# A change to a kernel

A Trainium2 kernel in raw Bass. Each change is traced through the code before it is run; then its result is given, and at the end why.

## The inputs

From the reference program:

~~~python
kernel_name = 'mk_adaln_d2_jaxref_r8_f3e6c4'
~~~

The reference program's inputs, by name, type and shape:

~~~text
L0_attn_x: float32 [1, 2048, 256]
L0_attn_Wq: float32 [256, 256]
L0_attn_Wk: float32 [256, 16]
L0_attn_Wv: float32 [256, 16]
L0_attn_Wo: float32 [256, 256]
L0_attn_bo: float32 [256]
L0_ffn_gate_weight: float32 [8, 256]
L0_ffn_wi: float32 [8, 256, 1024]
L0_ffn_wo: float32 [8, 1024, 256]
L0_c: float32 [1, 256]
L0_wmod: float32 [256, 1536]
L1_attn_W_in: float32 [256, 768]
L1_attn_b_in: float32 [768]
L1_attn_W_out: float32 [256, 256]
L1_attn_b_out: float32 [256]
L1_attn_gamma: float32 [256]
L1_attn_beta: float32 [256]
L1_ffn_gate_w: float32 [8, 256]
L1_ffn_w1: float32 [8, 512, 256]
L1_ffn_w2: float32 [8, 256, 512]
L1_ffn_w3: float32 [8, 512, 256]
L1_c: float32 [1, 256]
L1_wmod: float32 [256, 1536]
~~~

## The kernel

This version passes the check below. Parts that the changes do not touch are left out, as marked.

~~~python
import concourse.bass as bass
from concourse import mybir
from contextlib import ExitStack
FP = mybir.dt.float32
BF = mybir.dt.bfloat16
U32 = mybir.dt.uint32
ALU = mybir.AluOpType
ACT = mybir.ActivationFunctionType
AX = mybir.AxisListType
P = 128
T = 2048
D = 256
NT = T // P
KH = D // P
# ... lines 15 to 17 left out
QC = 512
NC = T // QC
TQ = QC // P
# ... lines 21 to 24 left out
E = 8
F0, CAP = 1024, 320
F1 = 512
BLK = 128
NB = (2 * T + E * (BLK - 1)) // BLK
# ... lines 30 to 51 left out
        last = nc.vector.bn_stats(k.stats[:, i, :], k.x[:, i, :])
    step(last)
    for i in tiles:
        last = nc.vector.bn_aggr(k.mv[:, i, :], k.stats[:, i, :])
# ... lines 56 to 60 left out
    last = nc.vector.bn_stats(k.stats[:, i, :], k.x[:, i, :])
# ... lines 62 to 76 left out
        last = nc.vector.tensor_scalar(k.h[:, i, :], k.x[:, i, :], k.mv[:, i, 0:1], k.rstd[:, i:i + 1],
                                       ALU.subtract, ALU.mult)
# ... lines 79 to 91 left out
        last = nc.scalar.activation(k.h[:, i, :], k.x[:, i, :], ACT.Identity, bias=k.nbias[:, i:i + 1],
                                    scale=k.rstd[:, i:i + 1])
# ... lines 94 to 101 left out
    for half in range(KH):
# ... lines 103 to 113 left out
RING = 3
# ... lines 115 to 181 left out
def phase_front(nc, k, a, sem, sb):
    groups, units, chunks, pairs, halves, start, upto, entries, NPRE, per_unit = front_schedule()
    at = {e: r for r, e in enumerate(entries)}
# ... lines 185 to 191 left out
    with ctx:
        sc = [ctx.enter_context(nc.psum_tensor(f"f_s{s}", [P, 2, QC], FP)) for s in range(2)]
        ring = [ctx.enter_context(nc.psum_tensor(f"f_r{s}", [P, QC], FP)) for s in range(RING)]
# ... lines 195 to 206 left out
        hT = k.h[:, 2 * TQ:4 * TQ, :].rearrange("p i d -> p (i d)").rearrange("p (s t n) -> p s t n", s=2, t=KH)
# ... lines 208 to 224 left out
        c_in, wmod_in = sem("f_c_in"), [sem(f"f_wmod_in{n}") for n in range(2)]
# ... lines 226 to 232 left out
        tp_done, hT_ready, pj_done, part_done = sem("f_tp_done"), sem("f_hT_ready"), sem("f_pj_done"), sem("f_part_done")
# ... lines 234 to 243 left out
        def bank(r):
# ... lines 245 to 248 left out
        def _(pe):
# ... lines 250 to 252 left out
            def turn(c):
                pe.wait_ge(xh_ready, c + 1)
                if c:
                    pe.wait_ge(hT_ready, 2 * c)
                for half in range(KH):
# ... lines 258 to 260 left out
                    last.then_inc(tp_done, 1)
            def project(c, j):
                pe.wait_ge(hT_ready, 2 * c + 2)
# ... lines 264 to 276 left out
            def vals(r, c):
                free(r)
                pe.wait_ge(hT_ready, 2 * c + 2)
# ... lines 280 to 284 left out
            def mod_rows(r, n):
                free(r)
                pe.wait_ge(wmod_in[1], 16)
                for t in range(KH):
                    last = nc.tensor.matmul(bank(r)[:, 0:D], silu_c[:, t, :], wmod[:, t, D * n:D * (n + 1)],
                                            start=(t == 0), stop=(t == KH - 1))
                last.then_inc(ring_done, 1)
# ... lines 292 to 308 left out
            def first_pass(r, n):
# ... lines 310 to 316 left out
                maxima_product(bank(r)[:, 0:w], s, hs, qt, ck, w).then_inc(ring_done, 1)
# ... lines 318 to 355 left out
            def values(u):
# ... lines 357 to 371 left out
            pe.wait_ge(wmod_in[0], 16)
# ... lines 373 to 426 left out
        def _(act):
# ... lines 428 to 432 left out
            def copy_turned(c):
                if c >= 2:
                    act.wait_ge(ring_done, at[("V", c - 2)] + 1)
                for half in range(KH):
                    act.wait_ge(tp_done, 2 * c + half + 1)
                    nc.scalar.activation(hT[:, c % 2, half, :], sc[0][:, half, :], ACT.Identity,
                                         bias=modcol[:, 0, half:half + 1], scale=modcol[:, 1, half:half + 1]).then_inc(hT_ready, 1)
            def piece(c, step, j):
# ... lines 441 to 444 left out
                else:
                    if c >= 2:
                        act.wait_ge(spilled[step], 16 * (c - 1))
                    nc.scalar.copy(parts[:, c % 2, step, j, :], pj[j]).then_inc(part_done, 1)
            def copy_mod(r, n):
                act.wait_ge(ring_done, r + 1)
                nc.scalar.copy(k.mod[:, 0, n, :], bank(r)[:, 0:D]).then_inc(ring_used[r % RING], 1)
            def copy_norm(r, i):
                act.wait_ge(ring_done, r + 1)
                nc.scalar.copy(onT[:, i % 2, :, :].rearrange("p t n -> p (t n)"),
                               bank(r)[:, 0:D]).then_inc(ring_used[r % RING], 1)
# ... lines 456 to 461 left out
            def copy_out(s):
# ... lines 463 to 465 left out
                nc.scalar.copy(oT[c][:, g, :], ot[:, :]).then_inc(o_copied, 1)
# ... lines 467 to 473 left out
            for c in range(NC):
# ... lines 475 to 478 left out
                if c < BY_DVE:
                    for j in range(2):
                        act.wait_ge(rest_done, 4 * c + j + 1)
                        nc.scalar.copy(parts[:, c % 2, 1, j, :], rest[:, j, :]).then_inc(part_done, 1)
# ... lines 483 to 510 left out
        def _(dve):
# ... lines 512 to 515 left out
            def normal(c):
                dve.wait_ge(rstd1_ready, c + 1)
                if c >= 2:
                    dve.wait_ge(tp_done, 2 * (c - 1))
# ... lines 520 to 524 left out
            def copy_v(r, c):
                dve.wait_ge(ring_done, r + 1)
                nc.vector.tensor_copy(vaug[:, TQ * c:TQ * (c + 1), 0:HD],
                                      bank(r)[:, 0:TQ * HD].rearrange("p (i d) -> p i d", d=HD)).then_inc(ring_used[r % RING], 1)
# ... lines 529 to 541 left out
            def maxima(r, n):
# ... lines 543 to 550 left out
                else:
                    nc.vector.reduce_max(mpart[:, s % 2, hs, t, ck:ck + 1], bank(r)[:, 0:w], AX.X).then_inc(ring_used[r % RING], 1)
# ... lines 553 to 566 left out
            def add_out(r, i):
                dve.wait_ge(ring_done, r + 1)
                dve.wait_ge(bias_added, i // TQ + 1)
                nc.vector.tensor_tensor(k.x[:, i, :], k.x[:, i, :], bank(r)[:, 0:D], ALU.add).then_inc(ring_used[r % RING], 1)
# ... lines 571 to 626 left out
        def _(sp):
# ... lines 628 to 632 left out
            sp.dma_start(wmod[:, :, 0:2 * D], wm[:, :, 0:2 * D]).then_inc(wmod_in[0], 16)
# ... lines 634 to 639 left out
            sp.dma_start(wmod[:, :, 2 * D:MODS * D], wm[:, :, 2 * D:MODS * D]).then_inc(wmod_in[1], 16)
# ... lines 641 to 673 left out
        def _(pool):
# ... lines 675 to 683 left out
            nc.gpsimd.tensor_scalar(minus[:, 0, :], k.ident[:, :], -1.0, None, ALU.mult).then_inc(minus_set, 1)
            for n in range(1, 3):
                nc.gpsimd.tensor_scalar(minus[:, n, :], k.ident[:, :], kpart[:, n:n + 1], None, ALU.mult).then_inc(minus_set, 1)
# ... lines 687 to 734 left out
def load_weights0(sp, k, a, e, s):
    sp.dma_start(k.wi[:, s, :, :], a.L0_ffn_wi[e, :, :].rearrange("(t p) n -> p t n", p=P)).then_inc(k.w_in0[s], 16)
# ... lines 737 to 748 stand in the diff
        sp.dma_start(raw[:, 1024 * m:1024 * (m + 1)].rearrange("p (f d) -> p f d", f=F1 // P),
                     w[e, :, :].rearrange("(f p) d -> p f d", p=P)).then_inc(k.raw_in[e], 16)
# ... lines 751 to 760 stand in the diff
        else:
            src = 2048 + F1 * (j % 2) + P * (2 * half + j // 2)
# ... lines 763 to 769 stand in the diff
        in_offset=bass.IndirectOffsetOnAxis(ap=k.tok_of[:, b:b + 1], axis=0)).then_inc(k.x_in1[b % 2], 16)
def load_mix(sp, k, a):
    def load(dst, src):
        sp.dma_start(dst, src).then_inc(k.mix_in, 16)
    load(k.w_in[:, :, :], a.L1_attn_W_in.rearrange("(t p) n -> p t n", p=P))
    load(k.b_kv[:, :], a.L1_attn_b_in[D:3 * D].partition_broadcast(P))
    load(k.rot_t[:, :, :, :], a.rot_t.rearrange("(i p) s n -> p i s n", p=P))
# ... lines 777 to 781 left out
SLOT_TILES = [(0, P), (P, P), (2 * P, CAP - 2 * P)]
NS0 = E * len(SLOT_TILES)
def gather_rows0(nc, k, e):
    s = e % 2
    for r, (r0, rn) in enumerate(SLOT_TILES):
        b = len(SLOT_TILES) * e + r
        nc.gpsimd.indirect_dma_start(
            out=k.rows0[0:rn, s, r, :], out_offset=None, in_=k.h_rows,
            in_offset=bass.IndirectOffsetOnAxis(ap=k.tok0[0:rn, b:b + 1], axis=0)).then_inc(k.rows0_in[s], 16)
def phase_router0(nc, k, a, sem):
    NST = len(SLOT_TILES)
    ctx = ExitStack()
    with ctx:
        def sb(name, shape, dt=FP):
            return ctx.enter_context(nc.sbuf_tensor("r0_" + name, shape, dt))
        def psum(name, shape):
# ... lines 798 to 805 stand in the diff
        iota_hi, iota_empty, tok1 = sb("iota_hi", [P, NT]), sb("iota_empty", [P, E, NST]), sb("tok1", [P, 1])
# ... lines 807 to 813 left out
        at_pos, at_blk = sb("at_pos", [P, NT, P], BF), sb("at_blk", [P, NT, NS0], BF)
        code = sb("code", [P, NT, 5, NS0], BF)
        w_part, w_left = sb("w_part", [P, 3, NT], BF), sb("w_left", [P, 2, NT])
        inv = sb("inv", [P, 5, E, NST])
        slot, taken, row = sb("slot", [P, E, NST]), sb("taken", [P, E, NST]), sb("row", [P, E, NST])
        wmod = k.flat1[:, 8192:11264].rearrange("p (t n) -> p t n", t=KH)
# ... lines 820 to 826 stand in the diff
        rows_done, mod_ready = sem("r0_rows_done"), sem("r0_mod_ready")
        block = ctx.enter_context(nc.Block())
        @block.sync
        def _(sp):
            with nc.allow_non_contiguous_dma(reason="2048 numbers, off the critical path"):
                for t in range(KH):
                    sp.dma_start(gT[:, t, :], a.L0_ffn_gate_weight[:, P * t:P * (t + 1)].rearrange("e p -> p e")).then_inc(gate_in, 16)
            load_weights0(sp, k, a, 0, 0)
            sp.dma_start(wmod[:, :, :], a.L1_wmod.rearrange("(t p) n -> p t n", p=P)).then_inc(wmod_in, 16)
# ... lines 836 to 846 left out
        @block.tensor
# ... lines 848 to 857 stand in the diff
                    last = nc.tensor.matmul(tp[n // 2][n % 2][:, :], k.mod[:, 1, GB, P * t:P * (t + 1)],
                                            wmod[:, t, QC * n:QC * (n + 1)], start=(t == 0), stop=(t == KH - 1))
                last.then_inc(rows_done, 1)
            pe.wait_ge(gate_in, 16 * KH)
            for q in range(NC):
                pe.wait_ge(h_ready, q + 1)
                if q >= 2:
                    pe.wait_ge(hT_ready, 2 * (q - 1))
                for last in transpose_quarter(nc, k, k.h, q, tp[q % 2]):
# ... lines 867 to 882 stand in the diff
            for i in range(NT):
                if i % (NT // 2) == 0:
                    pe.wait_ge(pos_ready, i // (NT // 2) + 1)
                last = invert(pinv[:, :, :, :].rearrange("p c e r -> p (c e r)"), 0, 2, i)
            last.then_inc(tok_done, 1)
            pe.wait_ge(code_ready, 1)
            for i in range(NT):
                last = invert(pinv_w[:, 0:3 * NS0], 2, 5, i)
            last.then_inc(weight_done, 1)
        @block.scalar
        def _(act):
            def turned(q):
# ... lines 895 to 908 stand in the diff
                act.wait_ge(rows_done, n + 1)
                nc.scalar.copy(k.mod[:, 1, 2 * n:2 * n + 2, :].rearrange("p m d -> p (m d)"),
                               tp[n // 2][n % 2][:, :]).then_inc(mod_ready, 1)
        @block.vector
        def _(dve):
# ... lines 914 to 923 left out
            dve.wait_ge(log_done, NC)
# ... lines 925 to 956 left out
            for half in range(2):
                some = slice(NT // 2 * half, NT // 2 * (half + 1))
                tt(at_pos[:, some, :], bcast(iota_pos[:, :], NT // 2), last_bcast(pos[:, some], P),
                   ALU.is_equal).then_inc(pos_ready, 1)
# ... lines 961 to 965 left out
            last.then_inc(code_ready, 1)
# ... lines 967 to 988 left out
        def _(pool):
# ... lines 990 to 993 left out
            numbers(iota_b[:, :], [[1, NS0]], 0, 0)
# ... lines 995 to 997 left out
            for r in range(NST - 1):
                numbers(iota_empty[:, :, r], [[2 * P, E]], T + P * r, 1)
# ... lines 1000 to 1007 stand in the diff
    NST = len(RT)
    ctx = ExitStack()
    with ctx:
        pt = [ctx.enter_context(nc.psum_tensor(f"p5_t{t}", [P, QC], FP)) for t in range(KH)]
        ph = [ctx.enter_context(nc.psum_tensor(f"p5_h{s}", [P, QC], FP)) for s in range(2)]
        pw = [ctx.enter_context(nc.psum_tensor(f"p5_w{s}", [P, QC], FP)) for s in range(2)]
        ring = pt + ph + pw
# ... lines 1015 to 1043 left out
        def _(pe):
            def transposes(i, s):
                e = 2 * i + s
                pe.wait_ge(k.rows0_in[s], i * 16 * NST + 16 * NST)
# ... lines 1048 to 1087 left out
            for n in range(IN_TAIL):
                if n % 6 == 0:
                    pe.wait_ge(k.raw_in[n // 6], 48)
                if n >= 6:
                    pe.wait_ge(k.w_dve if n % 2 else k.w_act, (n - 6) // 2 + 1)
                turn_half(nc, k, ring[n % 6], n).then_inc(k.w_done, 1)
        @block.scalar
        def _(act):
            nc.scalar.activation(unread[:, :], k.rstd[:, 0:1], ACT.Gelu).then_inc(gelu_done, 1)
            act.sem_inc(gelu_done, 1)
            with act.Fori(0, E // 2) as i:
                for s in range(2):
# ... lines 1100 to 1102 left out
                    nc.scalar.copy(rowsT[:, s, 1, :], pt[1][:, 0:CAP]).then_inc(rowsT_ready, 1)
# ... lines 1104 to 1106 left out
            for n in range(0, IN_TAIL, 2):
                act.wait_ge(k.w_done, n + 1)
                nc.scalar.copy(half_of(k, n), ring[n % 6][:, :]).then_inc(k.w_act, 1)
        @block.vector
        def _(dve):
# ... lines 1112 to 1125 left out
            for e in range(E):
                s = e % 2
                if e >= 2:
                    dve.wait_ge(stored[s], 16 * NST * (e // 2))
                for r, (r0, rn) in enumerate(RT):
                    b = NST * e + r
# ... lines 1132 to 1135 left out
            for n in range(1, IN_TAIL, 2):
                dve.wait_ge(k.w_done, n + 1)
# ... lines 1138 to 1143 stand in the diff
                    pool.wait_ge(t_done, e + 1)
                    gather_rows0(nc, k, e + 2)
                for r, (r0, rn) in enumerate(RT):
                    b = NST * e + r
# ... lines 1148 to 1152 left out
            for s in range(2):
                pool.wait_ge(stored[s], 16 * NST * (E // 2))
def phase_router1(nc, k, a, sem):
    ctx = ExitStack()
    with ctx:
        def sb(name, shape, dt=FP):
            return ctx.enter_context(nc.sbuf_tensor("r1_" + name, shape, dt))
        def psum(name, shape):
# ... lines 1161 to 1168 stand in the diff
        best, pri, rest = sb("best", [P, NT]), sb("pri", [P, NT, E]), sb("rest", [P, NT, E])
        desc, iota_b, iota_pos = sb("desc", [P, E]), sb("iota_b", [P, NB]), sb("iota_pos", [P, BLK])
        iota_end, iota_hi, tok1 = sb("iota_end", [P, NB]), sb("iota_hi", [P, 2 * NT]), sb("tok1", [P, 1])
# ... lines 1172 to 1175 left out
        pick, slot = sb("pick", [P, 2, NT, E]), sb("slot", [P, 2 * NT])
        slot_i, blk_of, pos = sb("slot_i", [P, 2 * NT], mybir.dt.int32), sb("blk_of", [P, 2 * NT]), sb("pos", [P, 2 * NT])
        code_of = sb("code_of", [P, 2, NT, 2, NB], BF)
        cmp_b, blk_e = sb("cmp_b", [P, NB, E]), sb("blk_e", [P, NB])
        inv = sb("inv", [P, NB])
# ... lines 1181 to 1189 stand in the diff
        def _(sp):
            with nc.allow_non_contiguous_dma(reason="2048 numbers, off the critical path"):
                for t in range(KH):
                    sp.dma_start(gT[:, t, :], a.L1_ffn_gate_w[:, P * t:P * (t + 1)].rearrange("e p -> p e")).then_inc(gate_in, 16)
# ... lines 1194 to 1200 left out
            sp.wait_ge(gate_in, 16 * KH)
        @block.tensor
# ... lines 1203 to 1215 stand in the diff
                if q >= 2:
                    pe.wait_ge(hT_ready, 2 * (q - 1))
                for last in transpose_quarter(nc, k, k.h, q, tp[q % 2]):
# ... lines 1219 to 1238 stand in the diff
                                            start=(j == 0 and i == 0), stop=(j == 1 and i == NT - 1))
            last.then_inc(inv_done, 1)
        @block.scalar
# ... lines 1242 to 1266 stand in the diff
            step = stepper(dve, k.dve_step, k.dve_steps)
            tt, ts, stt = nc.vector.tensor_tensor, nc.vector.tensor_scalar, nc.vector.scalar_tensor_tensor
# ... lines 1269 to 1275 left out
            dve.wait_ge(log_done, NC)
            step(nc.vector.tensor_copy(lg[:, :, :], plog[:, :, :]))
# ... lines 1278 to 1311 left out
            step(nc.vector.reduce_sum(slot[:, :], pick[:, :, :, :].rearrange("p j i e -> p (j i) e"), AX.X))
            step(nc.vector.tensor_copy(slot_i[:, :], slot[:, :]))
            step(ts(slot_i[:, :], slot_i[:, :], 7, None, ALU.arith_shift_right))
            step(nc.vector.tensor_copy(blk_of[:, :], slot_i[:, :]))
            step(stt(pos[:, :], blk_of[:, :], -float(BLK), slot[:, :], ALU.mult, ALU.add))
            step(tt(at_blk[:, :, :, :].rearrange("p j i b -> p (j i) b"), bcast(iota_b[:, :], 2 * NT),
                    last_bcast(blk_of[:, :], NB), ALU.is_equal))
            flat4 = "p j i b -> p (j i) b"
            step(ts(code_of[:, :, :, 0, :].rearrange(flat4), at_blk[:, :, :, :].rearrange(flat4), tok1[:, 0:1], None, ALU.mult))
            tt(code_of[:, :, :, 1, :].rearrange(flat4), at_blk[:, :, :, :].rearrange(flat4), last_bcast(iota_hi[:, :], NB),
# ... lines 1322 to 1328 stand in the diff
            step(nc.vector.tensor_copy(k.block_expert[:, :], blk_e[:, :]))
            dve.wait_ge(inv_done, 1)
            step(nc.vector.tensor_copy(inv[:, :], pinv[:, 0:NB]))
            step(stt(k.slot1[:, :], pinv[:, NB:2 * NB], float(P), inv[:, :], ALU.mult, ALU.add))
            ts(k.tok_of[:, :], k.slot1[:, :], -1.0, 0.0, ALU.add, ALU.max).then_inc(tok_ready, 1)
        @block.gpsimd
        def _(pool):
# ... lines 1336 to 1339 left out
            numbers(iota_b[:, :], [[1, NB]], 0, 0)
            numbers(iota_pos[:, :], [[1, BLK]], 0, 0)
            numbers(iota_end[:, :], [[BLK, NB]], 0, 0)
            numbers(iota_hi[:, :].rearrange("p (j i) -> p j i", j=2), [[0, 2], [1, NT]], 0, 0)
            numbers(tok1[:, :], [[0, 1]], 1, 1)
# ... lines 1345 to 1352 stand in the diff
        def sb(name, shape, dt=FP):
            return ctx.enter_context(nc.sbuf_tensor("m_" + name, shape, dt))
        def ps(name, shape):
            return ctx.enter_context(nc.psum_tensor("m_" + name, shape, FP))
# ... lines 1357 to 1365 stand in the diff
        w_in, w_out, b_kv, b_out, bq, rot_t = k.w_in, k.w_out, k.b_kv, k.b_out, k.bq, k.rot_t
# ... lines 1367 to 1370 left out
        b_part, b_rest = sb("b_part", [P, 2 * D], BF), sb("b_rest", [P, 2 * D])
        share = sb("share", [P, P], BF)
# ... lines 1373 to 1400 left out
        tp_done, xnT_ready = sem("m_tp_done"), sem("m_xnT_ready")
        k_done, v_done, vals_ready = sem("m_k_done"), sem("m_v_done"), sem("m_vals_ready")
# ... lines 1403 to 1412 left out
        def _(sp):
# ... lines 1414 to 1425 stand in the diff
            nc.gpsimd.memset(share[:, :], 1.0 / 64).then_inc(share_set, 1)
            pool.wait_ge(share_set, 1)
            nc.gpsimd.memset(share[64:P, :], 1.0 / 32).then_inc(share_set, 1)
# ... lines 1429 to 1434 left out
            def turn_products(i):
                pool.wait_ge(prod_ready, i + 1)
                nc.gpsimd.tensor_tensor(prods[:, i, 2:4, :], prods[:, i, 0::3, :], rot_t[:, i, :, :],
# ... lines 1438 to 1474 left out
        def _(dve):
# ... lines 1476 to 1489 left out
            def products(i):
                keys, values = pk[i % 2][:, :], vals[:, i % 2, :]
# ... lines 1492 to 1498 stand in the diff
                kp = keys[:, 0:R2].rearrange("p (n two) -> p n two", two=2)
                vp = values[:, 0:R2].rearrange("p (n two) -> p n two", two=2)
# ... lines 1501 to 1504 left out
            step(nc.vector.tensor_copy(b_part[:, :], b_kv[:, :]))
            step(tt(b_rest[64:P, :], b_kv[64:P, :], b_part[64:P, :], ALU.subtract))
            step(nc.vector.tensor_copy(b_part[64:P, :], b_rest[64:P, :]))
            step(tt(b_rest[96:P, :], b_rest[96:P, :], b_part[96:P, :], ALU.subtract))
            nc.vector.tensor_copy(b_part[96:P, :], b_rest[96:P, :]).then_inc(bpart_ready, 1)
# ... lines 1510 to 1575 left out
            dve.wait_ge(rstd3_ready, NC)
        @block.scalar
# ... lines 1578 to 1584 stand in the diff
                ln_normal(nc, act, inner, q, bias2_ready, normal_h)
            def turned(q):
                for half in range(KH):
                    act.wait_ge(tp_done, 2 * q + half + 1)
                    nc.scalar.activation(xnT[:, half, QC * q:QC * (q + 1)], tp[half][:, :], ACT.Identity,
                                         bias=k.beta[:, half:half + 1], scale=k.gamma[:, half:half + 1]).then_inc(xnT_ready, 1)
            def squares(i):
                for s in range(2):
# ... lines 1593 to 1595 left out
                    else:
                        act.wait_ge(vals_ready, i + 1)
# ... lines 1598 to 1603 left out
            nc.scalar.copy(wqT[:, :, :].rearrange("p t n -> p (t n)"), pwc[:, :]).then_inc(wqT_ready, 1)
# ... lines 1605 to 1609 left out
            for n in range(AT_START - 2, AT_START):
                keep_half(n)
            nested(0)
            turned(0)
            outer(3)
            nested(1)
            for q in range(NC):
                squares(TQ * q)
                squares(TQ * q + 1)
                if q + 1 < NC:
                    turned(q + 1)
                squares(TQ * q + 2)
# ... lines 1622 to 1631 stand in the diff
            pe.wait_ge(weights_in, 16 * MIX_LOADS)
            for m in range(KH):
                for t in range(KH):
                    last = nc.tensor.transpose(pwc[:, D * m + P * t:D * m + P * (t + 1)],
                                               w_in[:, t, P * m:P * (m + 1)], k.ident[:, :])
            last.then_inc(q_done, 1)
            for n in range(IN_TAIL, AT_START):
                if n % 6 == 0:
                    pe.wait_ge(k.raw_in[n // 6], 48)
                if n >= IN_TAIL + 2:
                    pe.wait_ge(k.w_act, n - 1 - BY_DVE0)
                turn_half(nc, k, ring[n % 2], n).then_inc(k.w_done, 1)
            def turn(q):
# ... lines 1645 to 1647 left out
                for last in transpose_quarter(nc, k, xn, q, tp):
                    last.then_inc(tp_done, 1)
            def keys_values(i):
                pe.wait_ge(xnT_ready, 2 * (i // TQ) + 2)
# ... lines 1652 to 1660 stand in the diff
                pe.wait_ge(trig_ready, TQ * (q + 1))
                pe.wait_ge(w_ready, q + 1)
                pe.wait_ge(k.w_act, AT_START - BY_DVE0)
                for j in range(TQ):
                    last = nc.tensor.matmul(pA[32 * j:32 * (j + 1), :], w_tok[:, TQ * q + j, :],
# ... lines 1666 to 1672 left out
            for q in range(NC):
# ... lines 1674 to 1678 left out
                if q >= 2:
                    sum_products(q - 2)
# ... lines 1681 to 1690 stand in the diff
                    last = nc.tensor.matmul(pwc[:, D * t:D * (t + 1)], wqT[:, m, P * t:P * (t + 1)], w_sc[:, m, :],
                                            start=(m == 0), stop=(m == KH - 1))
            last.then_inc(wc_done, 1)
# ... lines 1694 to 1699 stand in the diff
            for i in range(NT):
                if i >= 2:
                    pe.wait_ge(y_used, i - 1)
                for t in range(KH):
# ... lines 1704 to 1715 stand in the diff
    with ctx:
# ... lines 1717 to 1719 left out
        py = [ctx.enter_context(nc.psum_tensor(f"e1_y{s}", [P, D], FP)) for s in range(2)]
        pw = ctx.enter_context(nc.psum_tensor("e1_w", [P, 3, NB], FP))
        w_row = ctx.enter_context(nc.sbuf_tensor("w_row", [P, NB], FP))
        w_part = ctx.enter_context(nc.sbuf_tensor("w_part", [P, NB], FP))
        w_done = sem("e1_w_done")
        written = sem("e1_written")
        xb, x_in = k.xb, k.x_in1
        def small(name, shape, dt=FP):
            return ctx.enter_context(nc.sbuf_tensor("e1_" + name, shape, dt))
# ... lines 1729 to 1756 left out
        def _(pe):
# ... lines 1758 to 1797 left out
            def slot_weights():
# ... lines 1799 to 1804 left out
                last.then_inc(w_done, 1)
# ... lines 1806 to 1818 left out
        def _(act):
            def rows(i, s):
                b = 2 * i + s
                act.wait_ge(t_done, b + 1)
                nc.scalar.copy(xT[:, s, :, :], px[:, :, :]).then_inc(xT_ready, 1)
# ... lines 1824 to 1829 left out
            def gate_weights(i, s):
                e = act.value_load(k.block_expert[0:1, bass.ds(2 * i + s, 1)], min_val=0, max_val=E - 1)
                nc.scalar.copy(wg[:, s, :], k.w1T[:, e, 0, :]).then_inc(wg_ready, 1)
# ... lines 1833 to 1850 left out
        def _(dve):
# ... lines 1852 to 1896 left out
            def slot_weights():
                dve.wait_ge(w_done, 1)
# ... lines 1899 to 1927 left out
        def _(pool):
# ... lines 1929 to 1935 left out
                    out=k.sum1, out_offset=bass.IndirectOffsetOnAxis(ap=k.row_of[:, b:b + 1], axis=0),
                    in_=y[:, s, :], in_offset=None, compute_op=ALU.add).then_inc(stored[s], 16)
# ... lines 1938 to 1943 stand in the diff
            pool.wait_ge(stored[0], 16 * (PAIRS + 1))
# ... lines 1945 to 1971 left out
    a.rot_t = aps["rot_t"]
    return a
def build(nc, a, out, upto=99):
    ctx = ExitStack()
    with ctx:
        def sem(name):
            return ctx.enter_context(nc.semaphore(name))
# ... lines 1979 to 1982 left out
        def sbuf(stack, name, shape, dt=FP):
            return stack.enter_context(nc.sbuf_tensor("k_" + name, shape, dt))
# ... lines 1985 to 2002 left out
        k.ident = sbuf(ctx, "ident", [P, P])
        k.ident_bf = sbuf(ctx, "ident_bf", [P, P], BF)
        k.maskq = sbuf(ctx, "maskq", [P, P], BF)
        k.before = sbuf(ctx, "before", [P, P], BF)
# ... lines 2007 to 2014 left out
        k.flat1 = k.w1T[:, :, :, :].rearrange("p e m n -> p (e m n)")
        k.rot_t = sbuf(ctx, "rot_t", [P, NT, 2, 2 * ROT])
        k.raw_in = [sem(f"raw_in{e}") for e in range(E)]
        k.w_done, k.w_act, k.w_dve = sem("w_done"), sem("w_act"), sem("w_dve")
        mixer = ExitStack()
        k.w_in = sbuf(mixer, "w_in", [P, KH, 3 * D])
# ... lines 2021 to 2096 left out
~~~

## The check

Each version is built for the chip and then run in the instruction-level simulator with its race detector on. The run must end, and the outputs must be finite and agree with the reference within bounds. A version can fail by a data race, a semaphore race, a deadlock, NaN or inf, wrong values, a read of memory that it has not written, or a refusal by the build. The simulator fills memory that was never written with NaN and refuses most reads of bytes that still belong to an earlier tile.

## Change 1, to the kernel above

~~~diff
--- before.py
+++ after.py
@@ -737,12 +737,12 @@
     sp.dma_start(k.wo_e[:, s, :, :], a.L0_ffn_wo[e, :, :].rearrange("(t p) n -> p t n", p=P)).then_inc(k.w_in0[s], 16)
 MIX_LOADS = 8
 HALVES = 6 * E
+TURNED = [0, 1, 2, 3, 5, 4, 6, 7]
 def raw_of(k, e):
-    if e < 4:
-        return k.flat1[:, 3072 * (4 + e):3072 * (5 + e)]
-    if e in (5, 6):
-        return k.flat1[:, 3072 * (e + 1):3072 * (e + 2)]
-    return k.rot_t[:, :, :, :].rearrange("p i s n -> p (i s n)")[:, 0:3072]
+    if e in (4, 7):
+        return k.rot_t[:, :, :, :].rearrange("p i s n -> p (i s n)")[:, 0:3072]
+    slot = {0: 4, 1: 5, 2: 6, 3: 7, 5: 4, 6: 7}[e]
+    return k.flat1[:, 3072 * slot:3072 * (slot + 1)]
 def load_raw(sp, k, a, e):
     raw = raw_of(k, e)
     for m, w in enumerate((a.L1_ffn_w1, a.L1_ffn_w3)):
@@ -751,10 +751,10 @@
     sp.dma_start(raw[:, 2048:3072].rearrange("p (t f) -> p t f", t=KH),
                  a.L1_ffn_w2[e, :, :].rearrange("(t p) f -> p t f", p=P)).then_inc(k.raw_in[e], 16)
 def half_of(k, n):
-    return k.flat1[:, 512 * n:512 * (n + 1)]
+    at = 6 * TURNED[n // 6] + n % 6
+    return k.flat1[:, 512 * at:512 * (at + 1)]
 def turn_half(nc, k, bank, n):
-    e, m, half = n // 6, n // 2 % 3, n % 2
-    raw = raw_of(k, e)
+    raw, m, half = raw_of(k, TURNED[n // 6]), n // 2 % 3, n % 2
     for j in range(4):
         if m < 2:
             src = 1024 * m + D * j + P * half
@@ -763,7 +763,7 @@
         last = nc.tensor.transpose(bank[:, P * j:P * (j + 1)], raw[:, src:src + P], k.ident[:, :])
     return last
 BY_DVE0 = 6
-IN_TAIL, AT_START, REST = 12, 24, 40
+IN_TAIL, AT_START, IN_SUMS, IN_MIX = 12, 24, 30, 36
 def gather_row1(nc, k, b):
     nc.gpsimd.indirect_dma_start(
         out=k.xb[:, b % 2, :], out_offset=None, in_=k.h_rows,
@@ -798,8 +798,10 @@
             return ctx.enter_context(nc.psum_tensor("r0_" + name, shape, FP))
         tp = [[psum(f"tp{s}{t}", [P, QC]) for t in range(KH)] for s in range(2)]
         plog, prank, ptot = psum("plog", [P, NT, E]), psum("prank", [P, NT, E]), psum("ptot", [P, NT, E])
-        pinv, pinv_w = psum("pinv", [P, 2, E, NST]), tp[1][1]
-        gT = sb("gT", [P, KH, E])
+        plT = psum("plT", [P, QC])
+        pinv = plT[:, 0:2 * NS0].rearrange("p (c e r) -> p c e r", c=2, e=E)
+        pinv_w = tp[1][1]
+        gT, lT = sb("gT", [P, KH, E]), sb("lT", [P, 2, QC])
         hT = k.flat1[:, 12288:14336].rearrange("p (s t n) -> p s t n", s=2, t=KH)
         logits, best, diff = sb("logits", [P, NT, E]), sb("best", [P, NT]), sb("diff", [P, NT, E])
         desc, iota_pos, iota_b = sb("desc", [P, E]), sb("iota_pos", [P, P]), sb("iota_b", [P, NS0])
@@ -820,7 +822,7 @@
         gate_in, wmod_in, kept_x, kept_h = sem("r0_gate_in"), sem("r0_wmod_in"), sem("r0_kept_x"), sem("r0_kept_h")
         bias_ready, norm_ready, h_ready = sem("r0_bias_ready"), sem("r0_norm_ready"), sem("r0_h_ready")
         tp_done, hT_ready = sem("r0_tp_done"), sem("r0_hT_ready")
-        log_done = sem("r0_log_done")
+        lT_done, lT_ready, log_done = sem("r0_lT_done"), sem("r0_lT_ready"), sem("r0_log_done")
         iota_ready, chosen_ready, diff_ready, exp_done = sem("r0_iota_ready"), sem("r0_chosen_ready"), sem("r0_diff_ready"), sem("r0_exp_done")
         rank_done, pos_ready, code_ready = sem("r0_rank_done"), sem("r0_pos_ready"), sem("r0_code_ready")
         tok_done, weight_done, tok_ready = sem("r0_tok_done"), sem("r0_weight_done"), sem("r0_tok_ready")
@@ -848,10 +850,17 @@
         def _(pe):
             def logits(q):
                 pe.wait_ge(hT_ready, 2 * q + 2)
+                if q >= 1:
+                    pe.wait_ge(lT_ready, q)
+                for t in range(KH):
+                    last = nc.tensor.matmul(plT[0:E, :], gT[:, t, :], hT[:, q % 2, t, :],
+                                            start=(t == 0), stop=(t == KH - 1))
+                last.then_inc(lT_done, 1)
+            def turn_logits(q):
+                pe.wait_ge(lT_ready, q + 1)
                 for i in range(TQ):
-                    for t in range(KH):
-                        last = nc.tensor.matmul(plog[:, TQ * q + i, :], hT[:, q % 2, t, P * i:P * (i + 1)], gT[:, t, :],
-                                                start=(t == 0), stop=(t == KH - 1))
+                    last = nc.tensor.transpose(plog[:, TQ * q + i, :], lT[0:E, q % 2, P * i:P * (i + 1)],
+                                               k.ident[0:E, 0:E])
                 last.then_inc(log_done, 1)
             def mod_rows(n):
                 for t in range(KH):
@@ -867,16 +876,19 @@
                     last.then_inc(tp_done, 1)
                 if q >= 1:
                     logits(q - 1)
+                if q >= 2:
+                    turn_logits(q - 2)
             logits(NC - 1)
-            pe.wait_ge(wmod_in, 16)
-            mod_rows(0)
+            turn_logits(NC - 2)
+            turn_logits(NC - 1)
             pe.wait_ge(chosen_ready, 1)
             rhs = chosen[:, :, :].rearrange("p i e -> p (i e)")
             nc.tensor.matmul(prank[:, :, :].rearrange("p i e -> p (i e)"), k.before[:, :], rhs, start=True, stop=True)
             nc.tensor.matmul(ptot[:, :, :].rearrange("p i e -> p (i e)"), k.ones_bf[:, :], rhs,
                              start=True, stop=True).then_inc(rank_done, 1)
-            mod_rows(1)
-            mod_rows(2)
+            pe.wait_ge(wmod_in, 16)
+            for n in range(3):
+                mod_rows(n)
             def invert(out, c0, c1, i):
                 return nc.tensor.matmul(out, at_pos[:, i, :], code[:, i, c0:c1, :].rearrange("p c b -> p (c b)"),
                                         start=(i == 0), stop=(i == NT - 1))
@@ -895,14 +907,21 @@
                 for half in range(KH):
                     act.wait_ge(tp_done, 2 * q + half + 1)
                     if half == 0 and q >= 2:
-                        act.wait_ge(log_done, q - 1)
+                        act.wait_ge(lT_done, q - 1)
                     nc.scalar.copy(hT[:, q % 2, half, :], tp[q % 2][half][:, :]).then_inc(hT_ready, 1)
+            def copy_logits(q):
+                act.wait_ge(lT_done, q + 1)
+                if q >= 2:
+                    act.wait_ge(log_done, q - 1)
+                nc.scalar.copy(lT[0:E, q % 2, :], plT[0:E, :]).then_inc(lT_ready, 1)
             for q in range(3):
                 ln_normal(nc, act, k, q, bias_ready, norm_ready)
             turned(0)
             ln_normal(nc, act, k, 3, bias_ready, norm_ready)
             for q in range(1, NC):
                 turned(q)
+                copy_logits(q - 1)
+            copy_logits(NC - 1)
             act.wait_ge(diff_ready, 1)
             nc.scalar.activation(ex[:, :, :], diff[:, :, :], ACT.Exp).then_inc(exp_done, 1)
             for n in range(3):
@@ -1000,8 +1019,7 @@
             numbers(iota_empty[:, :, NST - 1], [[P, E]], 2 * (T + 2 * P * E), 1)
             pool.wait_ge(kept_h, 16 * NC)
             pool.wait_ge(tok_ready, 1)
-            for e in range(2):
-                gather_rows0(nc, k, e)
+            gather_rows0(nc, k, 0)
 def phase_experts0(nc, k, a, sem):
     NI = F0 // P
     RT = SLOT_TILES
@@ -1138,6 +1156,7 @@
                 nc.vector.tensor_copy(half_of(k, n), ring[n % 6][:, :]).then_inc(k.w_dve, 1)
         @block.gpsimd
         def _(pool):
+            gather_rows0(nc, k, 1)
             for e in range(E):
                 s = e % 2
                 if e + 2 < E:
@@ -1161,8 +1180,10 @@
             return ctx.enter_context(nc.psum_tensor("r1_" + name, shape, FP))
         tp = [[psum(f"tp{s}{t}", [P, QC]) for t in range(KH)] for s in range(2)]
         plog, prt = psum("plog", [P, NT, E]), psum("prt", [P, 2, NT * E])
-        pinv, pw = psum("pinv", [P, QC]), psum("pw", [P, QC])
-        ring = [pinv, pw]
+        plT, pw = psum("plT", [P, QC]), psum("pw", [P, QC])
+        pinv = plT
+        ring = [pw, tp[0][0], tp[0][1], tp[1][0]]
+        lT = sb("lT", [P, 2, QC])
         gT = sb("gT", [P, KH, E])
         hT = k.hT1[:, :].rearrange("p (s t n) -> p s t n", s=2, t=KH)
         lg, top, oh, at_blk = k.lg, k.top, k.oh, k.at_blk
@@ -1181,9 +1202,11 @@
         gate_in, kept_h = sem("r1_gate_in"), sem("r1_kept_h")
         bias_ready, norm_ready, h_ready = sem("r1_bias_ready"), sem("r1_norm_ready"), sem("r1_h_ready")
         tp_done, hT_ready, log_done = sem("r1_tp_done"), sem("r1_hT_ready"), sem("r1_log_done")
+        lT_done, lT_ready = sem("r1_lT_done"), sem("r1_lT_ready")
         iota_ready, chosen_ready, rank_done = sem("r1_iota_ready"), sem("r1_chosen_ready"), sem("r1_rank_done")
         delta_ready, exp_done = sem("r1_delta_ready"), sem("r1_exp_done")
-        code_ready, pos_ready = sem("r1_code_ready"), sem("r1_pos_ready")
+        code_ready = sem("r1_code_ready")
+        pos_ready = [sem(f"r1_pos_ready{j}") for j in range(2)]
         inv_done, tok_ready = sem("r1_inv_done"), sem("r1_tok_ready")
         block = ctx.enter_context(nc.Block())
         @block.sync
@@ -1203,13 +1226,18 @@
         def _(pe):
             def logits(q):
                 pe.wait_ge(hT_ready, 2 * q + 2)
+                if q >= 1:
+                    pe.wait_ge(lT_ready, q)
+                for t in range(KH):
+                    last = nc.tensor.matmul(plT[0:E, :], gT[:, t, :], hT[:, q % 2, t, :],
+                                            start=(t == 0), stop=(t == KH - 1))
+                last.then_inc(lT_done, 1)
+            def turn_logits(q):
+                pe.wait_ge(lT_ready, q + 1)
                 for i in range(TQ):
-                    for t in range(KH):
-                        last = nc.tensor.matmul(plog[:, TQ * q + i, :], hT[:, q % 2, t, P * i:P * (i + 1)], gT[:, t, :],
-                                                start=(t == 0), stop=(t == KH - 1))
+                    last = nc.tensor.transpose(plog[:, TQ * q + i, :], lT[0:E, q % 2, P * i:P * (i + 1)],
+                                               k.ident[0:E, 0:E])
                 last.then_inc(log_done, 1)
-            for n in range(REST, REST + 2):
-                turn_half(nc, k, ring[n % 2], n).then_inc(k.w_done, 1)
             pe.wait_ge(gate_in, 16 * KH)
             for q in range(NC):
                 pe.wait_ge(h_ready, q + 1)
@@ -1219,20 +1247,26 @@
                     last.then_inc(tp_done, 1)
                 if q >= 1:
                     logits(q - 1)
+                if q >= 2:
+                    turn_logits(q - 2)
             logits(NC - 1)
+            turn_logits(NC - 2)
+            turn_logits(NC - 1)
             pe.wait_ge(chosen_ready, 1)
             rhs = chosen[:, :, :].rearrange("p i e -> p (i e)")
             nc.tensor.matmul(prt[:, 0, :], k.before[:, :], rhs, start=True, stop=True)
             nc.tensor.matmul(prt[:, 1, :], k.ones_bf[:, :], rhs, start=True, stop=True).then_inc(rank_done, 1)
-            for n in range(REST + 2, HALVES):
-                if n == 6 * (E - 1):
-                    pe.wait_ge(k.raw_in[E - 1], 48)
-                pe.wait_ge(k.w_act, n - 1 - BY_DVE0)
-                turn_half(nc, k, ring[n % 2], n).then_inc(k.w_done, 1)
-            pe.wait_ge(k.w_act, HALVES - BY_DVE0)
+            pe.wait_ge(hT_ready, 2 * NC)
+            for n in range(IN_MIX, HALVES):
+                if n % 6 == 0:
+                    pe.wait_ge(k.raw_in[TURNED[n // 6]], 48)
+                if n >= IN_MIX + 4:
+                    pe.wait_ge(k.w_act, n - 3 - BY_DVE0)
+                turn_half(nc, k, ring[n % 4], n).then_inc(k.w_done, 1)
+            pe.wait_ge(lT_ready, NC)
             pe.wait_ge(code_ready, 1)
             for j in range(2):
-                pe.wait_ge(pos_ready, j + 1)
+                pe.wait_ge(pos_ready[j], 1)
                 for i in range(NT):
                     last = nc.tensor.matmul(pinv[:, 0:2 * NB], k.at_pos[:, j, i, :],
                                             code_of[:, j, i, :, :].rearrange("p s b -> p (s b)"),
@@ -1242,25 +1276,29 @@
         def _(act):
             def keep_half(n):
                 act.wait_ge(k.w_done, n + 1)
-                nc.scalar.copy(half_of(k, n), ring[n % 2][:, :]).then_inc(k.w_act, 1)
+                nc.scalar.copy(half_of(k, n), ring[n % 4][:, :]).then_inc(k.w_act, 1)
             def turned(q):
                 for half in range(KH):
                     act.wait_ge(tp_done, 2 * q + half + 1)
                     if half == 0 and q >= 2:
-                        act.wait_ge(log_done, q - 1)
+                        act.wait_ge(lT_done, q - 1)
                     nc.scalar.copy(hT[:, q % 2, half, :], tp[q % 2][half][:, :]).then_inc(hT_ready, 1)
+            def copy_logits(q):
+                act.wait_ge(lT_done, q + 1)
+                if q >= 2:
+                    act.wait_ge(log_done, q - 1)
+                nc.scalar.copy(lT[0:E, q % 2, :], plT[0:E, :]).then_inc(lT_ready, 1)
             for q in range(3):
                 ln_normal(nc, act, k, q, bias_ready, norm_ready)
             turned(0)
             ln_normal(nc, act, k, 3, bias_ready, norm_ready)
-            turned(1)
-            for n in range(REST, REST + 2):
-                keep_half(n)
-            turned(2)
-            turned(3)
+            for q in range(1, NC):
+                turned(q)
+                copy_logits(q - 1)
+            copy_logits(NC - 1)
             act.wait_ge(delta_ready, 1)
             nc.scalar.activation(k.ex[:, :, :, :], pick[:, :, :, :], ACT.Exp).then_inc(exp_done, 1)
-            for n in range(REST + 2, HALVES):
+            for n in range(IN_MIX, HALVES):
                 keep_half(n)
         @block.vector
         def _(dve):
@@ -1322,7 +1360,7 @@
                ALU.mult).then_inc(code_ready, 1)
             for j in range(2):
                 tt(k.at_pos[:, j, :, :], bcast(iota_pos[:, :], NT), last_bcast(pos[:, NT * j:NT * (j + 1)], BLK),
-                   ALU.is_equal).then_inc(pos_ready, 1)
+                   ALU.is_equal).then_inc(pos_ready[j], 1)
             step(tt(cmp_b[:, :, :], bcast(ends[:, :], NB), last_bcast(iota_end[:, :], E), ALU.is_le))
             step(nc.vector.reduce_sum(blk_e[:, :], cmp_b[:, :, :], AX.X))
             step(nc.vector.tensor_scalar_min(blk_e[:, :], blk_e[:, :], float(E - 1)))
@@ -1345,8 +1383,7 @@
             numbers(k.iota_empty[:, :], [[0, NB]], T, 1)
             pool.wait_ge(kept_h, 16 * NC)
             pool.wait_ge(tok_ready, 1)
-            for b in range(2):
-                gather_row1(nc, k, b)
+            gather_row1(nc, k, 0)
 def phase_mix(nc, k, a, sem):
     ctx = ExitStack()
     with ctx:
@@ -1357,9 +1394,9 @@
         R2 = 2 * ROT
         tp = [ps(f"tp{t}", [P, QC]) for t in range(KH)]
         pk = [ps(f"k{s}", [P, D]) for s in range(2)]
-        pv = [ps(f"v{s}", [P, D]) for s in range(2)]
+        pv = [ps(f"v{s}", [P, QC]) for s in range(2)]
         pA, pw = ps("pA", [P, 4 * R2]), ps("pw", [P, QC])
-        ring = [pA, pw]
+        ring, ring2 = [pA, pw], [pw, pv[0], pv[1]]
         pwc, pbc, pAt = tp[0], tp[1][:, 0:D], tp[1][:, D:D + KH]
         xn = k.flat1[:, 12288:16384].rearrange("p (i d) -> p i d", i=NT)
         xnT = sb("xnT", [P, KH, T])
@@ -1414,12 +1451,13 @@
             xv = k.sum0[0:T, :].rearrange("(i p) d -> p i d", p=P)
             for q in range(NC):
                 sp.dma_start(quarter(k.x, q), xv[:, TQ * q:TQ * (q + 1), :]).then_inc(x_in[q], 16)
+            sp.wait_ge(tp_done, KH * NC)
+            load_raw(sp, k, a, 5)
             sp.wait_ge(trig_ready, NT)
             load_raw(sp, k, a, 4)
             sp.wait_ge(A_done, 1)
-            load_raw(sp, k, a, 5)
             load_raw(sp, k, a, 6)
-            sp.wait_ge(k.w_done, 30)
+            sp.wait_ge(k.w_done, IN_MIX)
             load_raw(sp, k, a, 7)
         @block.gpsimd
         def _(pool):
@@ -1492,7 +1530,7 @@
                 dve.wait_ge(v_done, i + 1)
                 if i >= 2:
                     dve.wait_ge(norm_ready, 2 * (i - 1))
-                nc.vector.tensor_copy(values, pv[i % 2][:, :]).then_inc(vals_ready, 1)
+                nc.vector.tensor_copy(values, pv[i % 2][:, 0:D]).then_inc(vals_ready, 1)
                 dve.wait_ge(vals_ready, i + 1)
                 dve.wait_ge(norm_ready, 2 * i + 1)
                 tt(prods[:, i, 0:2, :].rearrange("p s d -> p (s d)"), keys, values, ALU.mult)
@@ -1578,7 +1616,8 @@
         def _(act):
             def keep_half(n):
                 act.wait_ge(k.w_done, n + 1)
-                nc.scalar.copy(half_of(k, n), ring[n % 2][:, :]).then_inc(k.w_act, 1)
+                bank = ring[n % 2] if n < AT_START else ring2[n % 3]
+                nc.scalar.copy(half_of(k, n), bank[:, :]).then_inc(k.w_act, 1)
             def outer(q):
                 ln_normal(nc, act, k, q, bias_ready, normal_x)
             def nested(q):
@@ -1622,10 +1661,12 @@
                 if q + 2 < NC:
                     nested(q + 2)
                 squares(TQ * q + 3)
+            for n in range(AT_START, IN_SUMS):
+                keep_half(n)
             act.wait_ge(A_ready, 1)
             act.wait_ge(wout_ready, 3)
             nc.scalar.activation(w_sc[:, 1, :], w_out[:, 1, :], ACT.Copy, scale=A[:, 1:2]).then_inc(wsc_ready, 1)
-            for n in range(AT_START, REST):
+            for n in range(IN_SUMS, IN_MIX):
                 keep_half(n)
         @block.tensor
         def _(pe):
@@ -1652,9 +1693,9 @@
                 for out, n, used, done in ((pv, 2, vals_ready, v_done), (pk, 1, prod_ready, k_done)):
                     if i >= 2:
                         pe.wait_ge(used, i - 1)
-                    nc.tensor.matmul(out[i % 2][:, :], share[:, :], b_part[:, D * (n - 1):D * n], start=True, stop=False)
+                    nc.tensor.matmul(out[i % 2][:, 0:D], share[:, :], b_part[:, D * (n - 1):D * n], start=True, stop=False)
                     for t in range(KH):
-                        last = nc.tensor.matmul(out[i % 2][:, :], xnT[:, t, P * i:P * (i + 1)], w_in[:, t, D * n:D * (n + 1)],
+                        last = nc.tensor.matmul(out[i % 2][:, 0:D], xnT[:, t, P * i:P * (i + 1)], w_in[:, t, D * n:D * (n + 1)],
                                                 start=False, stop=(t == KH - 1))
                     last.then_inc(done, 1)
             def sum_products(q):
@@ -1681,10 +1722,21 @@
                 keys_values(TQ * q + 3)
             sum_products(NC - 2)
             sum_products(NC - 1).then_inc(A_done, 1)
+            def turn_weights(n):
+                if n % 6 == 0:
+                    pe.wait_ge(k.raw_in[TURNED[n // 6]], 48)
+                if n >= AT_START + 3:
+                    pe.wait_ge(k.w_act, n - 2 - BY_DVE0)
+                turn_half(nc, k, ring2[n % 3], n).then_inc(k.w_done, 1)
+            pe.wait_ge(vals_ready, NT)
+            for n in range(AT_START, IN_SUMS):
+                turn_weights(n)
             pe.wait_ge(Arow_ready, 1)
             for t in range(KH):
                 last = nc.tensor.matmul(pAt[:, t:t + 1], A_rows[:, P * t:P * (t + 1)], ones[:, :], start=True, stop=True)
             last.then_inc(A_done, 1)
+            for n in range(IN_SUMS, IN_SUMS + 3):
+                turn_weights(n)
             pe.wait_ge(wsc_ready, 2)
             for t in range(KH):
                 for m in range(KH):
@@ -1694,6 +1746,8 @@
             for m in range(KH):
                 last = nc.tensor.matmul(pbc, bq_rep[:, m, :], w_sc[:, m, :], start=(m == 0), stop=(m == KH - 1))
             last.then_inc(wc_done, 1)
+            for n in range(IN_SUMS + 3, IN_MIX):
+                turn_weights(n)
             pe.wait_ge(wc_ready, 1)
             pe.wait_ge(prod_ready, NT)
             pe.wait_ge(norm_ready, 2 * NT)
@@ -1704,12 +1758,6 @@
                     last = nc.tensor.matmul(pk[i % 2][:, :], xnT[:, t, P * i:P * (i + 1)], w_c[:, t, :],
                                             start=(t == 0), stop=(t == KH - 1))
                 last.then_inc(y_done, 1)
-                n = AT_START + i
-                if n % 6 == 0:
-                    pe.wait_ge(k.raw_in[n // 6], 48)
-                if i >= 2:
-                    pe.wait_ge(k.w_act, n - 1 - BY_DVE0)
-                turn_half(nc, k, ring[n % 2], n).then_inc(k.w_done, 1)
 def phase_experts1(nc, k, a, sem, out):
     FT = F1 // P
     ctx = ExitStack()
@@ -1938,6 +1986,7 @@
             for b in range(NB + 4):
                 if 2 <= b < NB:
                     pool.wait_ge(t_done, b - 1)
+                if 1 <= b < NB:
                     gather_row1(nc, k, b)
                 if b >= 4:
                     scatter(b - 4, b % 2)
~~~

### Trace

1. Hunks in order.
- `TURNED`, `raw_of`, `half_of`, `turn_half`: a new turning order. Raw 5 moves to flat1 slot 4 and raw 6 stays in slot 7.
- Constants: `REST` goes; `IN_SUMS` = 30 and `IN_MIX` = 36 arrive.
- router0: bank `plT`, SBUF `lT`, semaphores `lT_done` and `lT_ready`, two-stage logits, `mod_rows` moved later, `gather_rows0(1)` moved to experts0.
- router1: the same logits, a ring of four banks, turns 36..47, `pos_ready` made a list, `gather_row1(1)` moved to experts1.
- mix: `pv` becomes a full bank, `ring2` is added, loads are reordered, turns 24..35 run between the sums and y.

2. Do the slots collide? A slot is 3072 columns.
- n=24..29: expert 5, raw in slot 4 (12288:15360), written to slot 5 (15360:18432).
- n=30..35: expert 4, raw in `rot_t`, written to slot 4. That destroys raw 5, whose last reader is turn 29. `act.wait_ge(k.w_done, n + 1)` is 31 at n=30, after in-order PE turns 24..29.
- n=36..41: expert 6, raw in slot 7, written to slot 6. Slot 6 held raw 2, read at n=12..17.
- n=42..47: expert 7, raw in `rot_t`, written to slot 7. Raw 6 was last read at n=41, and w_done 43 follows it.
- Each half lands at `6 * TURNED + n % 6`, its own expert's place. The map is a permutation, so all 48 halves are filled.

3. Are the raw loads early? `xn` is flat1[12288:16384], under raw 5. The load waits for `tp_done` 8 = KH*NC, one increment per half per quarter, so every transpose of `xn` has finished, and the writes of `xn` before them. Raw 4 still waits for `trig_ready` NT. Raw 6 in slot 7 waits for `A_done` 1, after turns 18..23 on PE. Raw 7 overwrites raw 4 in `rot_t` after w_done 36, meaning turns 0..35. Other users of flat1 in the left-out mix lines are not visible. The old code overwrote slots 4 and 5 from the y loop on; the new one does so earlier.

4. mix banks. tp 2, pk 2, pv 2, pA and pw come to 8 banks at most. The ring already copies 512 columns from `pA`, so 4*R2 is 512. `pv` at QC fits. Matmuls and the copy now use `[:, 0:D]`, so shapes agree with `values`. Before turn 25 writes pv[0], `pe.wait_ge(vals_ready, NT)` orders all 16 DVE reads. For `pw`, `sum_products` waits for `w_act` 18, which covers half 23 (24-6). Whether the left-out lines use `pw` otherwise cannot be seen.

5. `w_act` numbers in mix. After half n the count is n+1-6.
- n=27 reuses bank 0 (27%3) after 24: needs 19, wait is 27-2-6 = 19.
- n=30 needs half 27: 22, and the wait is 22.
- n=35 needs half 32: 27, and the wait is 27.
- `keep_half` picks `ring2[n % 3]` for n>=24, the same bank as PE.

6. Can mix lock up? PE does turns 24..29, and ACT copies 24..29 after its squares. PE then waits for `Arow_ready` from DVE, which needs A_done 1, already given. PE emits pAt, then turns 30..32, needing only halves 27..29. ACT waits for A_ready, makes w_sc, then keeps 30..35. PE passes `wsc_ready` without needing halves 30..32, then turn 33 waits for half 30, which ACT reaches. Raw 5 needs only transposes and raw 4 only trig_ready, so `sp` has no circular wait. The removed waits of the y loop guarded only removed turns.

7. router0 logits by hand.
- q=1: PE logits(0) gives lT_done 1. ACT turned(1), then copy_logits(0), gives lT_ready 1.
- q=2: PE transposes after hT_ready 2; logits(1) needs hT_ready 4 and lT_ready 1; turn_logits(0) gives log_done 1. ACT turned(2) needs lT_done 1.
- q=3: logits(2) needs hT_ready 6, lT_ready 2; turn_logits(1) gives log_done 2. ACT turned(3) needs lT_done 2; copy_logits(2) needs log_done 1.
- End: logits(3) needs lT_ready 3; copy_logits(3) needs log_done 2, already given. turn(2) and turn(3) follow, and log_done ends at NC, as DVE waits.

The reuse of hT is held by `lT_done` q-1, of plT by `lT_ready` q, of lT by `log_done` q-1. No cycle.

8. Operand legality. `plT[0:E, :]` is 8 x 512 fp32, one bank, from stationary gT [128,8] and moving hT [128,512]. The transpose takes [8,128] with an 8x8 identity into [128,8] fp32, at start partition 0. ACT reads and writes partitions 0:8, all written. The Trainium skill (PSUM) limits one matmul output to one bank; 512 fp32 meets it exactly, provided `plT` starts on a bank. Tensors under 2 KiB stand beside it. If the builder did not round them up to banks, the double-buffered `pk` pair of the passing kernel would share a bank between PE writes and DVE reads, so rounding is likely. Eight banks then hold for both routers: 4 + plog, prank, ptot, plT; and 4 + plog, prt, plT, pw.

9. `pinv` over `plT` in router0: before `invert`, turn_logits(3) waited for lT_ready 4, so ACT's last read is over, and i == 0 starts the group. `pinv_w` = tp[1][1] was read by hT_ready 8. `mod_rows` uses tp[0][0], tp[0][1], tp[1][0], all drained by then. Could DVE need mod_ready before chosen? Rows 1 and 2 already followed chosen_ready, and ACT copies all of them only after diff_ready, so a full-count wait stood later anyway.

10. router1. `pe.wait_ge(hT_ready, 2 * NC)` frees the tp banks before n=36..47. n=40 waits for 31 = half 36, n=47 for 38 = half 43; both sides use n%4. `pinv` is outside the ring, so dropping the final w_act wait leaves no hazard; `lT_ready` NC covers plT. Raw waits use raw_in[6] and raw_in[7]. `pos_ready[j]` gets one increment each and is waited at 1. ACT needs only delta_ready before keeping halves.

11. Gathers. experts0's pool issues `gather_rows0(1)` first, before e=0 gathers 2; rows0_in[1] still gets 48 before its first wait is met. experts1: b=1 gathers without t_done into unused xb slot 1, and b=2 waits for t_done 1. Each block b from 1 to 38 is gathered once and 0 in router1. Pool had waited for kept_h and tok_ready.

12. Space. `lT` adds 4 KiB per partition in each router; totals cannot be formed. About five semaphores are added; their total cannot be formed either. `REST` appears in no printed remaining line.

13. Weighing: no printed line shows a fault. The riskiest new access is the raw 5 load over `xn`, closed by `sp.wait_ge(tp_done, KH * NC)`. What remains is unseen aliasing in flat1, SBUF space and the semaphore count. The forecast is that the version will pass.

Verdict before the run: it passes the check (chance of passing: 82 in 100).

### Result

The version passed the check. It also gave the right result on a Trainium2 chip.

## Why change 1 passed

A near version deadlocked:

~~~text
DeadlockException: Deadlock detected!
simulate(): machine quiescent with 6 timeline(s) still parked — deadlock:
  Core 0: PE waits for PL, PL waits for PE.
  The program has branches, so an instruction said to be still to come may never run.
  Core 0: PE is stuck at I-13387 (EventSemaphore, just before kernel.py:1814): x_in1_1 (Sem194) is 0 and must be >= 16. PL I-15100 (DMACopy, kernel.py:768) would add 16, but comes 1 instruction after I-15099, where PL is stuck; 17 more instructions would add to it.
[cut]
~~~

From that version to this one:

~~~diff
--- before.py
+++ after.py
@@ -1987,4 +1987,5 @@
                 if 2 <= b < NB:
                     pool.wait_ge(t_done, b - 1)
+                if 1 <= b < NB:
                     gather_row1(nc, k, b)
                 if b >= 4:
~~~

The break that lay nearest is the handover of block 1's gather. router1's pool now issues only `gather_row1(nc, k, 0)`, so experts1 must issue block 1 itself. `if 1 <= b < NB:` does so at b = 1, outside the `t_done` wait, which starts at b = 2.

The near version lacks that line, so the gather falls under `if 2 <= b < NB:` and block 1 is never loaded. Blocks 0 and 2 use `x_in1[0]`; the first gather on `x_in1[1]` is then b = 3, after `pool.wait_ge(t_done, b - 1)` with value 2. PE cannot finish block 1 without `x_in1_1` at 16, so PE and pool wait for each other.

The message fits: `x_in1_1` is 0, and I-15100 comes one instruction after I-15099, where PL is stuck. NB is 5112 // 128 = 39. The odd blocks 3 to 37 make 18 gathers, which are I-15100 and "17 more". That I-15099 is the wait for 2 is likely, since the message does not print it. The deciding rule comes from code and message: the gather that a wait needs must be issued before a wait on that consumer's own result.

The trace in hindsight. The forecast was right. Step 11 decides it: "b=1 gathers without t_done" and "Each block b from 1 to 38 is gathered once" hold, with NB = 39 and block 0 in router1. Step 13 named another access as riskiest, the raw 5 load. Step 8's bank rounding was inferred, and steps 3, 4 and 12 left flat1 aliasing, other uses of `pw`, SBUF space and the semaphore count open; the pass, in the simulator and on the chip, settles these for this version.

To carry over. When a prologue load moves from one phase into the next phase's loop, list which iteration now issues each block, and check that the first load of every slot stands before any wait on work that needs that load.
